# Deeper one-hot ring with half-precision key columns, and the one-hots of a group built together ahead of the scan

A Trainium2 kernel in raw Bass, reviewed for correctness before it was run.

## The reference

~~~python
import numpy as np
import jax
import jax.numpy as jnp
def _softmax(x, axis=-1):
    return jax.nn.softmax(x, axis=axis)
def _gelu(x):
    return jax.nn.gelu(x, approximate=True)
def _silu(x):
    return jax.nn.silu(x)
def _sigmoid(x):
    return jax.nn.sigmoid(x)
def _layernorm(x, axis=-1, eps=1e-05):
    m = jnp.mean(x, axis=axis, keepdims=True)
    v = jnp.var(x, axis=axis, keepdims=True)
    return (x - m) / jnp.sqrt(v + eps)
def _scatter_add(tgt, idx, src, axis=0):
    return tgt.at[idx].add(src)
def _segment_sum(src, seg, n):
    return jax.ops.segment_sum(src, seg, n)
kernel_name = 'mk_gnn_resnorm_d2_gnn_r32_619fd0'
def setup_inputs(seed: int=0):
    np.random.seed(seed)
    _w = jnp.asarray
    def _rec_inputs():
        import jax
        import jax.numpy as jnp
        _gk = jax.random.key(seed)
        x = -0.000202 + 1 * jax.random.normal(jax.random.fold_in(_gk, 1), (3125, 128), jnp.float32)
        src = jax.random.randint(jax.random.fold_in(_gk, 2), (100000,), 0, 3125, jnp.int32)
        dst = jax.random.randint(jax.random.fold_in(_gk, 3), (100000,), 0, 3125, jnp.int32)
        _o = jnp.argsort(dst, stable=True)
        src = src[_o]
        dst = dst[_o]
        edge_weight = jax.random.uniform(jax.random.fold_in(_gk, 13), (100000,), jnp.float32, 0.0, 1)
        return (x, src, dst, edge_weight)
    x, src, dst, edge_weight = _rec_inputs()
    def _L0_gnn_setup():
        import jax, jax.numpy as jnp
        import numpy as np
        N_NODES = 50000
        N_EDGES = 25000
        HID = 128
        key = jax.random.key(seed)
        ks = jax.random.split(key, 10)
        s_msg = 1.0 / np.sqrt(2 * HID + 1)
        s_u1 = 1.0 / np.sqrt(2 * HID)
        s_u2 = 1.0 / np.sqrt(HID)
        return {'z': jax.random.normal(ks[0], (N_NODES, HID), dtype=jnp.float32), 'edge_weight': jax.random.uniform(ks[1], (N_EDGES,), dtype=jnp.float32), 'edge_src': jax.random.randint(ks[2], (N_EDGES,), 0, N_NODES), 'edge_dst': jax.random.randint(ks[3], (N_EDGES,), 0, N_NODES), 'Wm': jax.random.normal(ks[4], (2 * HID + 1, HID), dtype=jnp.float32) * s_msg, 'bm': jax.random.normal(ks[5], (HID,), dtype=jnp.float32) * s_msg, 'W1': jax.random.normal(ks[6], (2 * HID, HID), dtype=jnp.float32) * s_u1, 'b1': jax.random.normal(ks[7], (HID,), dtype=jnp.float32) * s_u1, 'W2': jax.random.normal(ks[8], (HID, HID), dtype=jnp.float32) * s_u2, 'b2': jax.random.normal(ks[9], (HID,), dtype=jnp.float32) * s_u2}
    _L0_gnn_all = _L0_gnn_setup()
    _L0_gnn_in = {k: v for k, v in _L0_gnn_all.items() if k in ('Wm', 'bm', 'W1', 'b1', 'W2', 'b2')}
    del _L0_gnn_all
    def _L1_gnn_setup():
        import jax, jax.numpy as jnp
        import numpy as np
        N_NODES = 50000
        N_EDGES = 25000
        IN_CH, HID_CH, OUT_CH = (128, 256, 128)
        def _glorot(key, shape):
            fan_in, fan_out = (shape[1], shape[0])
            lim = float(np.sqrt(6.0 / (fan_in + fan_out)))
            return jax.random.uniform(key, shape, jnp.float32, -lim, lim)
        def _sage_conv(x, src, dst, Wl, bl, Wr, n_nodes):
            msg = x[src]
            agg = jax.ops.segment_sum(msg, dst, num_segments=n_nodes)
            deg = jax.ops.segment_sum(jnp.ones((src.shape[0],), x.dtype), dst, num_segments=n_nodes)
            mean = agg / jnp.maximum(deg, 1.0)[:, None]
            return mean @ Wl.T + bl + x @ Wr.T
        key = jax.random.key(seed)
        ks = jax.random.split(key, 8)
        x = jax.random.normal(ks[0], (N_NODES, IN_CH), jnp.float32)
        edge_index = jax.random.randint(ks[1], (2, N_EDGES), 0, N_NODES, jnp.int64)
        return {'x': x, 'edge_index': edge_index, 'W1l': _glorot(ks[2], (HID_CH, IN_CH)), 'b1l': jnp.zeros((HID_CH,), jnp.float32), 'W1r': _glorot(ks[3], (HID_CH, IN_CH)), 'W2l': _glorot(ks[4], (OUT_CH, HID_CH)), 'b2l': jnp.zeros((OUT_CH,), jnp.float32), 'W2r': _glorot(ks[5], (OUT_CH, HID_CH))}
    _L1_gnn_all = _L1_gnn_setup()
    _L1_gnn_in = {k: v for k, v in _L1_gnn_all.items() if k in ('W1l', 'b1l', 'W1r', 'W2l', 'b2l', 'W2r')}
    del _L1_gnn_all
    return {'x': x, 'src': src, 'dst': dst, 'edge_weight': edge_weight, 'L0_gnn_Wm': _L0_gnn_in['Wm'], 'L0_gnn_bm': _L0_gnn_in['bm'], 'L0_gnn_W1': _L0_gnn_in['W1'], 'L0_gnn_b1': _L0_gnn_in['b1'], 'L0_gnn_W2': _L0_gnn_in['W2'], 'L0_gnn_b2': _L0_gnn_in['b2'], 'L1_gnn_W1l': _L1_gnn_in['W1l'], 'L1_gnn_b1l': _L1_gnn_in['b1l'], 'L1_gnn_W1r': _L1_gnn_in['W1r'], 'L1_gnn_W2l': _L1_gnn_in['W2l'], 'L1_gnn_b2l': _L1_gnn_in['b2l'], 'L1_gnn_W2r': _L1_gnn_in['W2r']}
def reference(x, src, dst, edge_weight, L0_gnn_Wm, L0_gnn_bm, L0_gnn_W1, L0_gnn_b1, L0_gnn_W2, L0_gnn_b2, L1_gnn_W1l, L1_gnn_b1l, L1_gnn_W1r, L1_gnn_W2l, L1_gnn_b2l, L1_gnn_W2r):
    import jax
    import jax.numpy as jnp
    def _L0_gnn_ref(z, edge_weight, edge_src, edge_dst, Wm, bm, W1, b1, W2, b2):
        import jax, jax.numpy as jnp
        import numpy as np
        N_NODES = 50000
        N_EDGES = 25000
        HID = 128
        n, H = z.shape
        Wd, Ws, ww = (Wm[:H], Wm[H:2 * H], Wm[2 * H])
        msgs = z[edge_dst] @ Wd + z[edge_src] @ Ws + edge_weight[:, None] * ww[None, :] + bm
        agg = jax.ops.segment_max(msgs, edge_dst, num_segments=n)
        deg = jax.ops.segment_sum(jnp.ones_like(edge_weight), edge_dst, num_segments=n)
        agg = jnp.where(deg[:, None] > 0, agg, jnp.zeros((), dtype=z.dtype))
        W1a, W1b = (W1[:H], W1[H:])
        hidden = jax.nn.relu(z @ W1a + agg @ W1b + b1)
        return hidden @ W2 + b2
    def _L1_gnn_ref(x, edge_index, W1l, b1l, W1r, W2l, b2l, W2r):
        import jax, jax.numpy as jnp
        import numpy as np
        N_NODES = 50000
        N_EDGES = 25000
        IN_CH, HID_CH, OUT_CH = (128, 256, 128)
        def _glorot(key, shape):
            fan_in, fan_out = (shape[1], shape[0])
            lim = float(np.sqrt(6.0 / (fan_in + fan_out)))
            return jax.random.uniform(key, shape, jnp.float32, -lim, lim)
        def _sage_conv(x, src, dst, Wl, bl, Wr, n_nodes):
            msg = x[src]
            agg = jax.ops.segment_sum(msg, dst, num_segments=n_nodes)
            deg = jax.ops.segment_sum(jnp.ones((src.shape[0],), x.dtype), dst, num_segments=n_nodes)
            mean = agg / jnp.maximum(deg, 1.0)[:, None]
            return mean @ Wl.T + bl + x @ Wr.T
        src, dst = (edge_index[0], edge_index[1])
        n = x.shape[0]
        h = _sage_conv(x, src, dst, W1l, b1l, W1r, n)
        h = jax.nn.relu(h)
        out = _sage_conv(h, src, dst, W2l, b2l, W2r, n)
        return out
    edge_index = jnp.stack([src, dst])
    x = _layernorm(x + _L0_gnn_ref(x, edge_weight, src, dst, L0_gnn_Wm, L0_gnn_bm, L0_gnn_W1, L0_gnn_b1, L0_gnn_W2, L0_gnn_b2), axis=-1)
    x = _layernorm(x + _L1_gnn_ref(x, edge_index, L1_gnn_W1l, L1_gnn_b1l, L1_gnn_W1r, L1_gnn_W2l, L1_gnn_b2l, L1_gnn_W2r), axis=-1)
    return x
_drawn_inputs = setup_inputs
def setup_inputs(seed=0):
    import zlib
    import numpy as np
    out = dict(_drawn_inputs(seed))
    spreads = {'L1_gnn_b1l': (0.0, 0.1), 'L1_gnn_b2l': (0.0, 0.1)}
    factors = {'edge_weight': 8.0}
    for name, (base, spread) in spreads.items():
        noise = np.random.default_rng([zlib.crc32(name.encode()), seed]).standard_normal(out[name].shape)
        drawn = base * np.exp(spread * noise) if base else spread * noise
        out[name] = jnp.asarray(drawn.astype(out[name].dtype))
    for name, factor in factors.items():
        out[name] = (out[name] * factor).astype(out[name].dtype)
    return out
~~~

## The kernel before

This version passed the check below.

Parts that the change does not touch are left out, as marked.

~~~python
import concourse.bass as bass
from concourse import mybir
from contextlib import ExitStack
P = 128
N = 3125
F = 128
HID2 = 256
E = 100000
NT = -(-N // P)
LASTN = N - (NT - 1) * P
SB = 256
NS = -(-E // SB)
LASTE = E - (NS - 1) * SB
NG = -(-NS // 2)
BB = -(-NS // P)
BLAST = NS - (BB - 1) * P
EW = 2 * NG * SB
W = 13
COLS = NT * W
AW = N + W
AWORDS = NT * AW // 2
HR = 4
GR = 4
RAW = 5
MR = 2
WR = 2
RC = 16
XG = 4
NX = -(-NT // XG)
NODST = 4095
BIG = 1.7e38
EPS = 1e-5
SLACK = 32
NBL = -(-N // 512)
LATE = NT - 3
ROWS = 4
LOAD = 8
STEP = -(-P // ROWS)
OWN = tuple(range(STEP + 6, NG - 2, STEP))
MERGED = 22 * P
ORDER = (0, 1, 2, 3, 4, 5, 6)
PAIRS = [(t, min(2, NT - t)) for j in ORDER for t in range(4 * j, min(4 * j + 4, NT), 2)]
PAIR_STARTS = [t for t, m in PAIRS]
SOURCES = [h for t, m in PAIRS for h in range(t, t + m)]
CHUNKS = ((0, 4), (4, 8), (8, 12), (12, 16), (16, 19), (19, 22), (22, NT))
MOST = 18
CR = 8
WIDE = 8
PICKS = ((33, 19), (47, 33), (61, 47), (75, 61), (89, 75), (103, 89), (117, 103), (131, 117), (145, 131))
PICKED = tuple(g for g, _ in PICKS)
SPLITS = ((11, 0, 8), (13, 8, 16), (15, 16, 24), (16, 24, NT))
HOTS = 4
RAWS = 3
ROW = AW // 2
SPARE = 1185
FREE = 2 * SPARE
NODES = "a source node, which is below N"
STARTS = "a superbatch's first destination node, which is below N"
def size(t):
    return LASTN if t == NT - 1 else P
def last_group(t):
    return min(NG - 1, 8 * t + 9)
def turn(t):
    return NG if t == NT - 1 else last_group(t)
def span(j):
    return (512 * j, 512 * j + 512) if j < 5 else (2560, MERGED) if j == 5 else (MERGED, N)
def columns(j):
    return CHUNKS[j][0] * P, min(CHUNKS[j][1] * P, N)
def parts_of(j):
    t0, t1 = CHUNKS[j]
    whole = min(t1, NT - 1) - t0
    return [(t0, whole, P)] + ([(NT - 1, 1, LASTN)] if t1 == NT else [])
def plan():
    made = []
    for p in range(4):
        s = 32 * p + 38
        for q in range(p):
            made.append((s, p, 4 * q, 4 * q + 4, True))
            s += 2
        s = max(s, 32 * p + 49)
        for j in range(p + 1):
            made.append((s, j, 4 * p, 4 * p + 4, j == 0))
# ... lines 83 to 95 left out
PIECES = plan()
LOADS = [c for c, p in enumerate(PIECES) if p[4]]
DEGREES = [(32 * p + 61 + i, p, 9 * i, min(9 * i + 9, NT)) for p in range(4) for i in range(3)]
DEGREES += [(174, 4, 0, 8), (175, 4, 8, 16), (176, 4, 16, NT), (188, 5, 0, NT), (NG + 3, 6, 0, NT)]
DEGREE_SLOTS = [k for k, _, _, h1 in DEGREES if h1 == NT]
DRAIN = ((NG + 2, 0, 4), (NG + 5, 4, 8), (NG + 6, 8, 12), (NG + 8, 12, 18), (NG + 9, 18, LATE))
def landings(g):
    return sum(0 if i in PICKED else 4 - (i in OWN) for i in range(g % GR, g + 1, GR))
def hots(k):
    return [(i, h) for i, (g, a) in enumerate(PICKS) if a <= k < g
            for h in range(NT * (k - a) // (g - a), NT * (k - a + 1) // (g - a))]
def supers(g):
    return range(2 * g, min(2 * g + 2, NS))
def edges(g):
    return len(supers(g)) * SB
def gnn_kernel(nc, x, src, dst, w, Wm, bm, W1, b1, W2, b2, W1lT, b1l, W1rT, W2lT, b2l, W2rT, out):
    f32, i32, bf16, f16, f32r = mybir.dt.float32, mybir.dt.int32, mybir.dt.bfloat16, mybir.dt.float16, mybir.dt.float32r
    ALU, ACT = mybir.AluOpType, mybir.ActivationFunctionType
    def dram(name, shape, dt=f32):
        return nc.dram_tensor(name, shape, dt, kind="Internal").ap()
# ... lines 116 to 127 left out
    with ctx:
        def sb(name, shape, dt=f32):
            return ctx.enter_context(nc.sbuf_tensor(name, shape, dt))
        def sem(name):
            return ctx.enter_context(nc.semaphore(name))
        def carve(base, *shapes):
            at, views = 0, []
            for dt, *dims in shapes:
                words = 1
                for d in dims:
                    words *= d
                words = -(-words // 2) if dt in (bf16, f16) else words
                v = base[:, at:at + words]
                v = v if dt == f32 else v.bitcast(dt)
                n = 1
                for d in dims:
                    n *= d
                v = v[:, 0:n]
                if len(dims) == 2:
                    v = v.rearrange("p (a b) -> p a b", b=dims[1])
                if len(dims) == 3:
                    v = v.rearrange("p (a b c) -> p a b c", b=dims[1], c=dims[2])
                if len(dims) == 4:
                    v = v.rearrange("p (a b c d) -> p a b c d", b=dims[1], c=dims[2], d=dims[3])
                at += words
                views.append(v)
            assert at <= base.shape[1], (at, base.shape)
            return views
        ident = sb("ident", [P, P])
        ones_b = sb("ones_b", [P, P], bf16)
        first_n = sb("first_n", [P, 8], i32)
        eps = sb("eps", [P, 1])
        large = sb("large", [P, 1], i32)
        cols = sb("cols", [P, 5])
        b2_c = sb("b2_c", [P, F])
        ww9 = sb("ww9", [P, F], bf16)
        w1a, w1b, wc, w2 = (sb(n, [P, F]) for n in ("w1a", "w1b", "wc", "w2"))
        w1r = sb("w1r", [P, HID2])
        st = sb("st", [P, 2, 6])
        mv = sb("mv", [P, 2, 2])
        sd = sb("sd", [P, 2])
        rs = sb("rs", [P, 2])
        bm_c, b1_c, c0_c, b1l_c = cols[:, 0:1], cols[:, 1:2], cols[:, 2:3], cols[:, 3:5]
        node_c = sb("node_c", [P, NT])
        adj_at = -(-nc.sbuf_base // 32) * 32
        adj_w = sb("adj_w", [P, AWORDS])
        adj = adj_w[:, :].bitcast(bf16).rearrange("p (h n) -> p h n", n=AW)
        (xin, xT, zs_s, dst_i, src_i, w_s, dst_f, src_f, hi_i, hi_f, lo_f, rel, key_f, ends_f, key3_f, key2_f, res,
         wp_s, mask_s, io_i, num_i, num_f, dn_i, dn_f, bad, over, wd, wdT, ww_row, ww_res, ww_p, none_s, count_e, all_i) = carve(
            adj_w,
            (f32, NT, F), (f32, NT * P), (f32, NT, F),
            (i32, BB, SB), (i32, BB, SB), (f32, BB, SB), (f32, BB, SB), (f32, BB, SB), (i32, BB, SB), (f32, BB, SB),
            (f32, BB, SB), (f32, BB, SB), (f32, BB, SB), (f32, BB, SB), (f32, BB, SB), (f32, BB, P), (f32, BB, SB),
            (bf16, 3, BB, SB), (bf16, BB, SB),
            (i32, 512), (i32, BB), (f32, BB), (i32, BB), (f32, BB), (f32, 6, BB), (f32, 5), (f32, F), (f32, F),
            (f32, F), (f32, F), (bf16, 3, F), (bf16, 2), (f32, BB), (i32, NT))
        high_at, low_at = ROW - 2 * F, ROW - F
        zs_raw = adj_w.rearrange("p (h n) -> p h n", n=ROW)[:, :, low_at:ROW]
        zs_r = [nc.alloc_sbuf_tensor_at(f"zs_r{n}", [P, (h1 - h0) * ROW], f32r, offset=adj_at + 4 * h0 * ROW)[:, :]
                .rearrange("p (h n) -> p h n", n=ROW) for n, (_, h0, h1) in enumerate(SPLITS)]
        zs_high = [z[:, :, high_at:low_at] for z in zs_r]
        zs_low = [z[:, :, low_at:ROW] for z in zs_r]
        def spare(row, rows):
            return adj_w.rearrange("p (h n) -> p h n", n=ROW)[:, row:row + rows, SPARE:SPARE + P]
        keys = [spare(4 * i, 4) for i in range(2)]
        hot_r = [nc.alloc_sbuf_tensor_at(f"hot_r{i}", [P, 4 * ROW], f32r, offset=adj_at + 32 * ((ROW * (8 + 4 * i) + SPARE) // 8))[:, :]
                 .rearrange("p (h n) -> p h n", n=ROW)[:, :, 0:P] for i in range(HOTS)]
        AREA = 15776
        area_at = -(-nc.sbuf_base // 32) * 32
        area = sb("area", [P, AREA])
        (aggT, xr0, xTt, _, tmp, hT, pt, zr, xr1, edge,
         src_n, lo_n, key_n, key3_n, key2_n, gring, hot_l, hot_d, hot_x, S, St, mask, sel, i_key, i_hi, i_rel, quad, raw_w) = carve(
            area,
            (f32, AW), (f32, F), (f32, P), (bf16, P), (f32, P), (f32, P), (bf16, 3, F), (f32, 2, P), (f32, P), (bf16, WR, 512),
            (i32, 2, NS), (f32, 2, NS), (f32, 2, NS), (bf16, 2, 2 * NG), (bf16, NS + 1),
            (f32, GR * 4, F),
            (bf16, HR, 2, P), (bf16, HR, 2, COLS), (bf16, HR, NT + 1),
            (f32, 2, 512), (f32, 512), (bf16, MR, 512), (f32, 2, 2, 2, W),
            (f16, COLS + 1), (bf16, NT + 1), (bf16, W + 1), (bf16, 4, 3 * F), (f32, 1024))
        raw_l = raw_w.rearrange("p (a b) -> p a b", b=512)
        far = [aggT[:, FREE + 256 * i:FREE + 256 * i + 256].bitcast(bf16).rearrange("p (a e) -> p a e", e=P) for i in range(RAWS)]
        quads = quad, raw_w[:, 0:6 * F].bitcast(bf16).rearrange("p (a b) -> p a b", b=3 * F)
        own = raw_w[:, 6 * F:8 * F].rearrange("p (a f) -> p a f", f=F)
        ws = quad.rearrange("p a b -> p (a b)").bitcast(f32)[:, 0:F]
        def raw(g):
            return aggT[:, 512 * g:512 * g + 512] if g < 3 else raw_l[:, g - 3, :]
        wp9 = edge[0:9]
        d0_r = edge[64:65].bitcast(i32).rearrange("p a b -> p (a b)")
        own_r = edge[96:97].bitcast(i32)
        def strips(j):
            a, b = span(j)
            n = 3 if j == 6 else 4
            return n, (b - a) // n
        def degree_rows(j):
            if j < 4:
                at = 24 * ROW + (SPARE if j < 3 else ROW - P)
                return adj_w[:, at:at + P]
            at = 6 * F if j == 5 else 7 * F
            return raw_w[:, at:at + F]
        (_, x1_0, b2b, _, w1l, w2_0, gparts, late, zrT, hB, w2_1, sc_0, sc_1, x1_1) = carve(
            area,
            (f32, AW), (f32, 2, 2, F), (f32, F), (f32, 512), (f32, HID2), (f32, HID2),
            (bf16, NT, 3 * F), (bf16, NT - 20, 3 * F), (f32, 2, 512), (f32, 2, 2, 512), (f32, HID2), (f32, 512),
            (f32, 512), (f32, 2, 2, F))
        G_AT = AW + 5 * F + 512 + 2 * HID2
        RING_AT = G_AT + NT * 3 * F // 2
        def rounded(name, shape, at):
            return nc.alloc_sbuf_tensor_at(name, shape, f32r, offset=-(-(area_at + 4 * at) // 32) * 32)
        g_most = rounded("g_most", [P, MOST, 2, F], G_AT)
        g_few = rounded("g_few", [P, NT - MOST, 2, F], 0)
        counts = rounded("counts", [P, CR, 512], RING_AT)
        def g_of(h):
            n = SOURCES.index(h)
            return g_most[:, n] if n < MOST else g_few[:, n - MOST]
        def g_pair(n):
            t, m = PAIRS[n]
            at = SOURCES.index(t)
            return g_most[0:size(t), at:at + m] if at < MOST else g_few[0:size(t), at - MOST:at - MOST + m]
        w2lr, scT = (w2_0, w2_1), (sc_0, sc_1)
        def x1g(n):
            return (x1_0, x1_1)[n % 4 // 2][:, n % 2]
        def part(h):
            return gparts[:, h, :] if h < 20 else late[:, h - 20, :]
        def x_rows(t):
            return (xr0, xr1)[t % 2]
        zr_last = gparts[:, 20:22, :].rearrange("p a b -> p (a b)").bitcast(f32)[:, 0:HID2].rearrange("p (a b) -> p a b", b=P)
        def zr_of(t):
            return zr_last if t == NT - 1 else zr
        hT_last = gparts[:, NT - 2, :].bitcast(f32)[:, 0:F]
        def hid(t):
            return hT_last if t == NT - 1 else hT
        (_, ev0, yv0, st2, mv2, sd2, rs2) = carve(
            area, (f32, (NT - MOST) * 2 * F + 8), (f32, 512), (f32, 4, F), (f32, 2, 4, 6), (f32, 2, 4, 2), (f32, 2, 4), (f32, 2, 4))
        (_, yv1, ev1) = carve(area, (f32, G_AT - 2 * HID2 - 512), (f32, 4, F), (f32, 512))
        ev, yv = (ev0, ev1), (yv0, yv1)
        def rx(j):
            return (x1_0, x1_1)[j % 2].rearrange("p a b f -> p (a b) f")
        (q_idx, q_mask, q_wp, q_on, q_rows, q_S, q_carry, q_out, node_i, node, q_dst_i, q_dst, q_junk, q_acc, q_cnt, q_has, q_scl,
         q_end, q_e, q_x, q_xT, q_a, q_aT, q_h, q_y, q_o, q_r, q_wd, q_w1l, q_w2l, q_w2r, q_bm, q_b2l, q_one) = carve(
            adj_w,
            (i32, 2), (bf16, SB), (bf16, SB), (f32, SB), (f32, 2, F), (f32, SB), (f32, 1), (f32, 2, P), (i32, NT), (f32, NT),
            (i32, SB), (f32, SB), (f32, 2 * NT, SB), (f32, 2, NT), (f32, 2, NT), (f32, NT), (f32, NT),
            (i32, NT), (f32, F), (f32, F), (f32, P), (f32, F), (f32, P), (f32, 2, P), (f32, F), (f32, F), (f32, F),
            (f32, F), (f32, HID2), (f32, 2, F), (f32, 2, F), (f32, F), (f32, F), (f32, P))
        bank = [ctx.enter_context(nc.psum_tensor(f"bank{i}", [P, 512], f32)) for i in range(8)]
# ... lines 273 to 324 left out
        IN, LANDED = 96, 32
        PE_RUN, ACT_RUN, DVE_RUN = 2 * NS, NS, 3 * NS + 1
        PE_TILE, ACT_TILE, DVE_TILE = (5, 3, 0), (4, 2, 1), (7, 2, 5)
        DVE_COUNT = 3 * NS + 5
# ... lines 329 to 341 left out
        def tiled(table, t, m):
            return table[t * P:(t + m) * P, :].rearrange("(t p) f -> p t f", p=P)
        def slots(k, off):
            return k - off if 0 <= k - off < NG else None
        def tiles(k, off, late=0):
            return [t for t in range(NT) if turn(t) + off + (late if t >= NT - 2 else 0) == k]
        def last_tile(k, off, late):
            return [t for t in range(NT) if turn(t) + off + (late if t == NT - 1 else 0) == k]
        SLOTS = NG + 5 + 17
# ... lines 351 to 362 left out
        LAST = len(CHUNKS)
        @block.sync
        def _(sp):
# ... lines 366 to 424 left out
            def usual():
# ... lines 426 to 467 left out
                def load_key(i):
# ... lines 469 to 471 left out
                    row = src[512 * g:512 * g + 512].rearrange("(o a e) -> o a e", o=1, e=P)
                    sp.dma_start(keys[i % 2].bitcast(i32), row.broadcast_to([P, 4, P])).then_inc(l_key, 16)
                def load_sources():
                    sp.wait_ge(wc_sb, 1)
# ... lines 476 to 478 left out
                sp.wait_ge(zs_st, 16 * NX)
                for k in range(NG + 5):
                    if 2 <= k < NG:
                        load_edges(k)
                    if k == 9:
# ... lines 484 to 499 left out
                sp.wait_ge(made, NS)
                sp.wait_ge(picked, NG)
                sp.wait_ge(t_ps, NG)
                sp.wait_ge(x1_st, 32 * 20)
                for i, (a, b) in enumerate(((0, 8), (8, 16), (16, 20))):
# ... lines 505 to 666 left out
        def _(act):
# ... lines 668 to 729 left out
            def usual():
                starts = []
                def adjacent(g):
                    for s in supers(g):
                        if s % RC == 0:
                            starts[:] = nc.values_load_multi_w_load_instructions(
# ... lines 736 to 777 left out
                def key_to_float(i):
                    act.wait_ge(l_key, 16 * (i + 1))
                    nc.scalar.copy(keys[i % 2], keys[i % 2].bitcast(i32)).then_inc(key_float, 1)
                def distance(i, h):
                    u = NT * i + h
# ... lines 783 to 800 left out
                for k in range(SLOTS):
                    if k == 3:
                        copy_raw(4)
                    if slots(k, 2) is not None:
                        adjacent(k - 2)
                    if slots(k, 1) is not None:
                        messages(k - 1)
                    for n, (at, h0, h1) in enumerate(SPLITS):
# ... lines 809 to 897 left out
        def _(pool):
# ... lines 899 to 905 left out
            def gathers(g):
# ... lines 907 to 912 left out
                elif g >= GR:
                    pool.wait_ge(t_ps, g - GR + 1)
                for s in supers(g):
                    for u in range(1 if g in OWN and s % 2 else 2):
                        pool.indirect_dma_start(gring[:, g % GR * 4 + s % 2 * 2 + u, :], None, x if g < RAW else zs_d[0:N, :],
                                                bass.IndirectOffsetOnAxis(ap=first_n[:, 2 * s + u:2 * s + u + 1] if g < 2 else src_n[:, u, s:s + 1], axis=0)).then_inc(landed[g % GR], 16)
            for g in range(RAW):
                gathers(g)
            pool.wait_ge(zs_st, 16 * NX)
            def usual():
                for g in range(RAW, NG):
                    gathers(g)
                def cast(u):
# ... lines 926 to 938 left out
            def general():
                pool.wait_ge(q_begin, 16 * 6)
                nc.gpsimd.iota(node_i[:, :], pattern=[[P, NT]], base=0, channel_multiplier=1).then_inc(q_noded, 1)
                def run(q, i, table, loads):
                    pool.wait_ge(q_in[q], i * IN + loads)
                    pool.sem_inc(q_noted, 1)
                    for u in range(2):
                        pool.indirect_dma_start(q_rows[:, u, :], None, table,
                                                bass.IndirectOffsetOnAxis(ap=q_idx[:, u:u + 1], axis=0)).then_inc(q_got[q], 16)
                def runs(q, table):
# ... lines 949 to 953 left out
                def ends(q, free):
                    for t in range(NT):
                        if t:
                            pool.wait_ge(q_dve, free(t))
                        pool.indirect_dma_start(q_e[:, :], None, run_d[0:NS * SB, :],
                                                bass.IndirectOffsetOnAxis(ap=q_end[:, t:t + 1], axis=0)).then_inc(q_ends[q], 16)
                runs(0, zs_d[0:N, :])
# ... lines 961 to 970 left out
        def _(dve):
# ... lines 972 to 994 left out
            dve.wait_ge(l_src, 48)
            link(nc.vector.tensor_scalar(hi_i[:, :, :], src_i[:, :, :], 7, None, ALU.logical_shift_right))
            nc.vector.tensor_copy(hi_f[:, :, :], hi_i[:, :, :])
            dve.wait_ge(dst_f_ready, 1)
# ... lines 999 to 1046 left out
            nc.vector.scalar_tensor_tensor(bad[:, 5, :].unsqueeze(2), first, 2.0 * SLACK, num_f[:, :].unsqueeze(2), ALU.subtract, ALU.is_gt)
            link(nc.vector.tensor_scalar(over[0:1, 2:3], dst_f[0:1, 0, 0:1], 0.0, None, ALU.is_gt))
            nc.vector.tensor_tensor(bad[:, 4, :], bad[:, 0, :], count_e[:, :], ALU.is_gt)
            link(nc.vector.tensor_scalar(bad[:, 0, :], bad[:, 0, :], float(W - 1), None, ALU.is_gt))
            nc.vector.tensor_reduce(over[:, 0:1], bad[:, :, 0:BB - 1], mybir.AxisListType.XY, ALU.add)
            link(nc.vector.tensor_reduce(over[0:BLAST, 1:2], bad[0:BLAST, :, BB - 1:BB], mybir.AxisListType.XY, ALU.add))
            link(nc.vector.tensor_reduce(over[:, 3:4], over[:, 0:3], mybir.AxisListType.X, ALU.add))
            nc.vector.tensor_scalar(over[:, 3:4], over[:, 3:4], 1.0, None, ALU.min).then_inc(bad_ready, 1)
            dve.wait_ge(bad_ps, 1)
            nc.vector.tensor_copy(large[0:1, 0:1], bank[4][0:1, 0:1]).then_inc(large_ready, 1)
# ... lines 1057 to 1060 left out
            def usual():
                def one_hots(s):
                    if s >= HR:
                        dve.wait_ge(ae_ps, s - HR + 2)
                    r = s % HR
                    for u in range(2):
                        nc.vector.tensor_scalar(hot_l[:, r, u, :], i_key[:, 0:P], lo_n[:, u, s:s + 1], None, ALU.is_equal)
                        nc.vector.tensor_scalar(hot_d[:, r, u, :], i_key[:, 0:COLS], key_n[:, u, s:s + 1], None, ALU.is_equal)
                    nc.vector.tensor_scalar(hot_x[:, r, 0:NT], i_hi[:, 0:NT], key2_n[:, s:s + 1], None, ALU.is_equal).then_inc(made, 1)
                def pick(g):
                    if g >= 2:
# ... lines 1072 to 1075 left out
                def scan(g):
                    n = edges(g)
                    dve.wait_ge(t_ps, g + 1)
                    dve.wait_ge(l_mask[g % MR], 16 * (g // MR + 1))
                    if g:
                        dve.wait_ge(scanned, g)
                    nc.vector.tensor_tensor_scan(S[:, g % 2, 0:n], mask[:, g % MR, 0:n], (G_BANK if g in PICKED else T_BANK[g % 2])[:, 0:n],
                                                 S[:, (g + 1) % 2, 511:512] if g else 0.0, ALU.min, ALU.max).then_inc(scanned, 1)
                def add_piece(c, j, first):
                    a, b = span(j)
                    acc, made_by = aggT[:, a:b], (bank[0] if j == 6 else L_BANK)
                    dve.wait_ge(piece_ps, c + 1)
                    if c:
                        dve.wait_ge(acc_sb, c)
                    if first:
                        nc.vector.tensor_copy(acc, made_by[:, 0:b - a]).then_inc(acc_sb, 1)
                    else:
                        nc.vector.tensor_tensor(acc, made_by[:, 0:b - a], acc, ALU.add).then_inc(acc_sb, 1)
                def degree_row(j):
                    n, w = strips(j)
                    dve.wait_ge(deg_ps, j + 1)
                    if j in (1, 2, 6):
                        dve.wait_ge(scale_st, 16 * j)
                    nc.vector.tensor_scalar(degree_rows(j)[0:32 * n, 0:w], L_BANK[0:32 * n, 0:w], 1.0, None, ALU.max).then_inc(deg_sb, 1)
                def scale_from(j):
                    n, w = strips(j)
                    dve.wait_ge(deg_sb, j + 1)
                    rows = degree_rows(j)[0:32 * n, 0:w]
                    nc.vector.reciprocal(rows, rows).then_inc(scale_sb, 1)
                def stats(t):
                    k = size(t)
                    y = tmp[0:k, :]
                    dve.wait_ge(o_ps, t + 1)
                    if t:
                        dve.wait_ge(parts_sb, t)
                    nc.vector.tensor_tensor(y, M0[0:k, 2 * P:2 * P + F], x_rows(t)[0:k, :], ALU.add).then_inc(y_sb, 1)
                    dve.wait_ge(y_sb, t + 1)
                    link(nc.vector.tensor_tensor(y, y, b2_c[0:k, :], ALU.add))
                    link(nc.vector.bn_stats(st[0:k, 0, :], y))
                    nc.vector.bn_aggr(mv[0:k, 0, :], st[0:k, 0, :]).then_inc(var_sb, 1)
                def normed(t):
                    k = size(t)
                    dve.wait_ge(sd_sb, t + 1)
                    link(nc.vector.reciprocal(rs[0:k, 0:1], sd[0:k, 0:1]))
                    nc.vector.tensor_scalar(hid(t)[0:k, :], tmp[0:k, :], mv[0:k, 0, 0:1], rs[0:k, 0:1], ALU.subtract, ALU.mult).then_inc(x1_sb, 1)
                def three_parts(t):
                    k = size(t)
                    p, rest = (pt[0:k] if t < NT - 2 else part(t)[0:k, :].rearrange("p (a f) -> p a f", f=F)), tmp[0:k, :]
                    if t >= NT - 2:
                        dve.wait_ge(ae_ps, NS)
                    dve.wait_ge(x1_sb, t + 1)
                    link(nc.vector.tensor_copy(p[:, 0, :], hid(t)[0:k, :]))
                    link(nc.vector.tensor_tensor(rest, hid(t)[0:k, :], p[:, 0, :], ALU.subtract))
                    link(nc.vector.tensor_copy(p[:, 1, :], rest))
                    nc.vector.tensor_tensor(p[:, 2, :], rest, p[:, 1, :], ALU.subtract).then_inc(parts_sb, 1)
                def low_part(n, h0, h1):
                    dve.wait_ge(zs_high_sb, n + 1)
                    k = size(h0)
                    nc.vector.tensor_tensor(zs_low[n][0:k], zs_raw[0:k, h0:h1, :], zs_high[n][0:k].bitcast(f32), ALU.subtract).then_inc(zs_low_sb, 1)
                for k in range(SLOTS):
                    hot = supers(k - 1) if slots(k, 1) is not None else ()
                    for s in hot[:1]:
                        one_hots(s)
                    if k < NG:
                        scan(k)
                    for c, s, j, h0, h1, _ in pieces(k, 1) + pieces(k):
                        if (s if j == 5 else s + (h1 - h0) // 2 - 1) == k:
                            add_piece(c, j, j not in [p[1] for p in PIECES[:c]])
                    if slots(k, 1) is not None:
                        pick(k - 1)
                    for s in hot[1:]:
                        one_hots(s)
                    for t in tiles(k, 9):
                        three_parts(t)
                    for t in tiles(k, 8):
                        normed(t)
                    for t in tiles(k, 6):
                        stats(t)
                    if k in DEGREE_SLOTS[:6]:
                        degree_row(DEGREE_SLOTS.index(k))
                    if k - 1 in DEGREE_SLOTS[:6]:
                        scale_from(DEGREE_SLOTS.index(k - 1))
                    for n, (at, h0, h1) in enumerate(SPLITS):
                        if at == k:
                            low_part(n, h0, h1)
                    if k == NG + 10:
                        add_piece(len(PIECES), 6, True)
                        degree_row(6)
                        scale_from(6)
                def mean(i):
                    j = ORDER[i]
                    n = width(j)
                    dve.wait_ge(l1_ps, i + 1)
                    dve.wait_ge(l_sc[i % 2], 16 * (i // 2 + 1))
                    dve.wait_ge(acc_sb, len(PIECES) + 1)
                    m = aggT[:, 512 * j:512 * j + n]
                    link(nc.vector.tensor_tensor(m, bank[i % 3][:, 0:n], m, ALU.add))
                    nc.vector.tensor_tensor(m, m, scT[i % 2][:, 0:n], ALU.mult).then_inc(mean_sb, 1)
                def joined(i):
                    n = width(ORDER[i])
                    dve.wait_ge(h1_ps, i + 1)
                    dve.wait_ge(l_zr, 16 * (i + 1))
                    if i >= 2:
                        dve.wait_ge(gr_ps, pairs_of(i - 2)[-1] + 1)
                    dve.wait_ge(zr_ps, NT)
                    for a in range(2):
                        last = nc.vector.tensor_tensor(hB[:, i % 2, a, 0:n], bank[3 + a][:, 0:n], zrT[:, a, 0:n], ALU.add)
                    last.then_inc(h1_pre, 1)
                def split(n):
                    t, m = PAIRS[n]
                    k = size(t)
                    b = bank[5 + n % 3][0:k, 0:m * HID2].rearrange("p (t f) -> p t f", f=HID2)
                    a = x1g(n)[0:k, 0:m, :]
                    dve.wait_ge(l_x1[n % 4], 16 * (n // 4 + 1))
                    dve.wait_ge(g_high, n + 1)
                    high = g_pair(n)[:, :, 0, :].bitcast(f32)
                    nc.vector.tensor_tensor(g_pair(n)[:, :, 1, :], b[:, :, 0:F], high, ALU.subtract).then_inc(g_sb, 1)
                    nc.vector.tensor_tensor(a, b[:, :, F:2 * F], a, ALU.add).then_inc(r_sb, 1)
                def cast(u):
                    j, i = divmod(u, NT)
                    a, b = columns(j)
                    if u >= CR:
                        dve.wait_ge(l2_step, u - CR + 1)
                    else:
                        dve.wait_ge(gr_ps, len(PAIRS))
                    nc.vector.tensor_copy(counts[0:size(SOURCES[i]), u % CR, 0:b - a], adj[0:size(SOURCES[i]), SOURCES[i], a:b]).then_inc(cast_dve, 1)
                mean(0)
                for j in range(NBL + 1):
                    if j + 1 < NBL:
                        mean(j + 1)
                    if j < NBL:
                        joined(j)
# ... lines 1208 to 1268 left out
            def general():
# ... lines 1270 to 1274 left out
                def run(q, i):
                    at = dve_at(q) + 1
                    dve.wait_ge(q_pe, i * 2 + (pe_at(q) + 1))
                    dve.wait_ge(q_dve, i * 3 + at)
                    nc.vector.tensor_scalar(q_on[:, :], q_mask[:, :], 0.0, None, ALU.is_gt).then_inc(q_dve, 1)
                    dve.wait_ge(q_dve, i * 3 + (at + 1))
                    m, op0, op1 = (q_mask, ALU.min, ALU.max) if q == 0 else (q_on, ALU.mult, ALU.add)
# ... lines 1282 to 1293 left out
                def count(i, n):
# ... lines 1295 to 1299 left out
                    for a, op in enumerate((ALU.is_le, ALU.is_lt)):
                        for t in range(NT):
                            last = nc.vector.tensor_scalar(q_junk[:, a * NT + t, 0:n], q_dst[:, 0:n], node[:, t:t + 1], None, op, ALU.add,
                                                           accum_out=q_acc[:, a, t:t + 1])
                    last.then_inc(q_dve, 1)
# ... lines 1305 to 1324 left out
                dve.wait_ge(q_dve, at + 1)
                nc.vector.tensor_scalar(q_has[:, :], q_scl[:, :], 1.0, None, ALU.min).then_inc(q_dve, 1)
                dve.wait_ge(q_dve, at + 2)
                nc.vector.tensor_scalar(q_scl[:, :], q_scl[:, :], 1.0, None, ALU.max).then_inc(q_dve, 1)
                dve.wait_ge(q_dve, at + 3)
                nc.vector.reciprocal(q_scl[:, :], q_scl[:, :]).then_inc(q_dve, 1)
                dve.wait_ge(q_dve, at + 4)
                nc.vector.tensor_tensor(q_scl[:, :], q_scl[:, :], q_has[:, :], ALU.mult).then_inc(q_dve, 1)
                for t in range(NT):
# ... lines 1334 to 1338 left out
                    dve.wait_ge(q_dve, at + 1)
                    nc.vector.tensor_scalar(q_a[0:k, :], q_a[0:k, :], q_has[0:k, t:t + 1], None, ALU.mult).then_inc(q_dve, 1)
                    dve.wait_ge(q_pe, pe_now + 5)
                    nc.vector.tensor_tensor(q_y[0:k, :], bank[4][0:k, 0:F], q_x[0:k, :], ALU.add).then_inc(q_dve, 1)
# ... lines 1343 to 1346 left out
                for t in range(NT):
                    k, at, pe_now = size(t), dve_at(2) - NT * 2 + 2 * t, pe_at(1) + PE_RUN + 3 * t
                    dve.wait_ge(q_ends[1], 16 * t + 16)
                    dve.wait_ge(q_tile[1], 48 * t + 16)
                    nc.vector.tensor_scalar(q_a[0:k, :], q_e[0:k, :], q_scl[0:k, t:t + 1], None, ALU.mult).then_inc(q_dve, 1)
                    dve.wait_ge(q_pe, pe_now + 3)
                    nc.vector.tensor_copy(q_o[0:k, :], bank[4][0:k, 0:F])
# ... lines 1354 to 1364 left out
        def _(pe):
# ... lines 1366 to 1460 left out
            def usual():
# ... lines 1462 to 1467 left out
                def adjacent(g):
                    for s in supers(g):
                        o, r, q = A_BANK[s % 2], s % HR, (s - 1) % HR
                        pe.wait_ge(made, s + 1)
                        if s >= 2:
# ... lines 1473 to 1480 left out
                    pe.wait_ge(st_sb, g + 1)
                    for s in supers(g):
                        o = A_BANK[s % 2]
                        for u in range(2):
# ... lines 1485 to 1498 left out
                def degree(j, h0, h1):
                    a, b = span(j)
                    if h0 == 0:
                        pe.wait_ge(ae_sb, NS if j == 6 else supers(last_group(b // P - 1))[-1] + 1)
                        pe.wait_ge(acc_sb, len([p for p in PIECES if p[0] < DEGREE_SLOTS[j]]))
                    n, w = strips(j)
# ... lines 1505 to 1510 left out
                def values(t):
                    k = size(t)
                    pe.wait_ge(xr_sb, t + 1)
                    pe.wait_ge(ae_sb, supers(last_group(t))[-1] + 1)
                    if t:
                        pe.wait_ge(y_sb, t)
# ... lines 1517 to 1548 left out
                def half_piece(c, j, h0, h1, at):
                    n = len([i for i in LOADS if i <= c]) - 1
                    if at == h0:
                        pe.wait_ge(l_quad[n % 2], 16 * (n // 2 + 1))
                        pe.wait_ge(ae_sb, supers(last_group(span(j)[1] // P - 1))[-1] + 1)
                        if c:
                            pe.wait_ge(acc_sb, c)
# ... lines 1556 to 1562 left out
                def pick_rows(i, h):
# ... lines 1564 to 1570 left out
                    for part_of in (zs_high[at], zs_low[at]):
                        last = nc.tensor.matmul(G_BANK.rearrange("p (a e) -> p a e", e=P), part_of[0:n, h - SPLITS[at][1], :], hot_r[u % HOTS][0:n],
                                                start=h == 0 and part_of is zs_high[at], stop=False)
                    last.then_inc(hot_used, 1)
                def drain_piece(h0, h1):
# ... lines 1576 to 1589 left out
                for k in range(SLOTS):
# ... lines 1591 to 1597 left out
                    if k == 3:
                        raw_T(4)
                    if 2 <= k < NG:
                        rows_T(k)
                    if slots(k, 2) is not None:
                        adjacent(k - 2)
                    if slots(k, 1) is not None:
                        products(k - 1)
                    for t in tiles(k, 11):
# ... lines 1607 to 1620 left out
                    for at, h0, h1 in DRAIN:
                        if at == k:
                            if h0 == 0:
                                pe.wait_ge(ae_sb, NS)
                                pe.wait_ge(scanned, NG)
                            drain_piece(h0, h1)
                    if k == NG + 10:
                        for n in (1, 2):
                            layer1(n, LATE, NT - 1)
                    if k == NG + 11:
                        pe.wait_ge(acc_sb, len(PIECES) + 1)
                        layer1(0, LATE, NT - 1)
# ... lines 1633 to 1691 left out
            def general():
# ... lines 1693 to 1726 left out
                for t in range(NT):
# ... lines 1728 to 1738 left out
                    for o, wt in ((bank[4][0:k, 0:F], q_w2l), (bank[4][0:k, F:2 * F], q_w2r)):
                        for a in range(2):
                            last = nc.tensor.matmul(o, q_h[:, a, 0:k], wt[:, a, :], start=a == 0, stop=a == 1 and wt is q_w2l)
                    last = nc.tensor.matmul(bank[4][0:k, F:2 * F], q_one[0:1, 0:k], q_b2l[0:1, :], start=False, stop=True)
                    last.then_inc(q_pe, 1)
                runs(2)
            by_shape(pe, usual, general)
_INS = ["x", "src", "dst", "edge_weight", "L0_gnn_Wm", "L0_gnn_bm", "L0_gnn_W1", "L0_gnn_b1", "L0_gnn_W2", "L0_gnn_b2",
        "L1_gnn_W1l", "L1_gnn_b1l", "L1_gnn_W1r", "L1_gnn_W2l", "L1_gnn_b2l", "L1_gnn_W2r"]
_TRANSPOSED = ["L1_gnn_W1l", "L1_gnn_W1r", "L1_gnn_W2l", "L1_gnn_W2r"]
def kernel(**inputs):
# ... lines 1750 to 1755 left out
    for name in _INS:
# ... lines 1757 to 1759 left out
        args.append(nc.dram_tensor(f"in_{name}_dram", a.shape, _mybir.dt.from_np(a.dtype), kind="ExternalInput").ap())
    args.append(nc.dram_tensor("out_0_dram", (N, F), _mybir.dt.float32, kind="ExternalOutput").ap())
# ... lines 1762 to 1765 left out
~~~

## The change

The one-hot ring that feeds the adjacency matmuls grows from four to five superbatches, so the Vector engine can build both superbatches of a group at the top of its slot, before `scan(k)`, without waiting for the adjacency matmul of the same slot. Room comes from keeping the per-edge scalar columns `lo_n` and `key_n` as f16. Their meaningful values are small integers that f16 holds exactly, and they are compared with the f16 iota `i_key`.

~~~diff
--- before.py
+++ after.py
@@ -18,9 +18,9 @@
 W = 13
 COLS = NT * W
 AW = N + W
 AWORDS = NT * AW // 2
-HR = 4
+HR = 5
 GR = 4
 RAW = 5
 MR = 2
 WR = 2
@@ -198,9 +198,9 @@
         (aggT, xr0, xTt, _, tmp, hT, pt, zr, xr1, edge,
          src_n, lo_n, key_n, key3_n, key2_n, gring, hot_l, hot_d, hot_x, S, St, mask, sel, i_key, i_hi, i_rel, quad, raw_w) = carve(
             area,
             (f32, AW), (f32, F), (f32, P), (bf16, P), (f32, P), (f32, P), (bf16, 3, F), (f32, 2, P), (f32, P), (bf16, WR, 512),
-            (i32, 2, NS), (f32, 2, NS), (f32, 2, NS), (bf16, 2, 2 * NG), (bf16, NS + 1),
+            (i32, 2, NS), (f16, 2, NS), (f16, 2, NS), (bf16, 2, 2 * NG), (bf16, NS + 1),
             (f32, GR * 4, F),
             (bf16, HR, 2, P), (bf16, HR, 2, COLS), (bf16, HR, NT + 1),
             (f32, 2, 512), (f32, 512), (bf16, MR, 512), (f32, 2, 2, 2, W),
             (f16, COLS + 1), (bf16, NT + 1), (bf16, W + 1), (bf16, 4, 3 * F), (f32, 1024))
@@ -1132,20 +1132,18 @@
                     dve.wait_ge(zs_high_sb, n + 1)
                     k = size(h0)
                     nc.vector.tensor_tensor(zs_low[n][0:k], zs_raw[0:k, h0:h1, :], zs_high[n][0:k].bitcast(f32), ALU.subtract).then_inc(zs_low_sb, 1)
                 for k in range(SLOTS):
-                    hot = supers(k - 1) if slots(k, 1) is not None else ()
-                    for s in hot[:1]:
-                        one_hots(s)
+                    if slots(k, 1) is not None:
+                        for s in supers(k - 1):
+                            one_hots(s)
                     if k < NG:
                         scan(k)
                     for c, s, j, h0, h1, _ in pieces(k, 1) + pieces(k):
                         if (s if j == 5 else s + (h1 - h0) // 2 - 1) == k:
                             add_piece(c, j, j not in [p[1] for p in PIECES[:c]])
                     if slots(k, 1) is not None:
                         pick(k - 1)
-                    for s in hot[1:]:
-                        one_hots(s)
                     for t in tiles(k, 9):
                         three_parts(t)
                     for t in tiles(k, 8):
                         normed(t)
~~~

## The check

The check is the build for the chip, then a run in the instruction-level simulator with its race detector on. The run must end, and the outputs must be finite and agree with the reference within bounds. The ways it can end:

A. it passes
B. a data race: two accesses to the same memory (SBUF, PSUM or DRAM) that nothing orders, a PSUM bank conflict among them
C. a semaphore race: a wait that different increments can meet, or an increment or clear that is not ordered with a wait and can change what the wait sees
D. deadlock or hang: instructions wait on each other for ever, whether the build finds the cycle, the simulator stops, or the run times out
E. NaN or inf turns up in an output or on the way
F. wrong values: finite, but they differ from the reference by more than the check allows
G. a read of memory that was never written or still holds another tile's data, or an access out of bounds
H. the build refuses the kernel: no space, an operand or instruction that the hardware rules do not allow, or a check of the builder such as low-precision accumulation
I. the chip stops the program with an error

## The review, before the run

**Space.** The first carve of `area` used 15775 of 15776 words. Two f16 columns save 2·391 = 782. `hot_l`, `hot_d` and `hot_x` grow by 128 + 325 + 13 = 466. The new total is 15459, so the assert holds.

**Ring and deadlock.** `one_hots(s)` waits `ae_ps >= s - HR + 2`. The +2 covers `hot_x`, which the next superbatch appears to read through `q = (s-1) % HR`. In slot k the later one is s = 2k-1, which now needs `ae_ps >= 2k-4`. That is exactly what s = 2k-2 needed before the change, at the same place ahead of `scan(k)`. PE supplies it in slot k-1 from `made` of slot k-2, so there is no cycle. `made` still totals NS = 391.

**Numerics and dtype.** `lo` is 0..127 and useful keys are 0..324, all exact in f16. Padded edges (`NODST`) should give keys near a thousand, which match nothing. The Trainium skill (DVE scalar operands) says [P,1] scalars are read at their own dtype, fp16 included. `key2_n` is already a bf16 scalar in the same kind of compare. The writers of `lo_n` and `key_n` are hidden, but the layout suggests converting copies from PSUM.

**Overlays.** This is the real risk. The later carve of the same `area` has fixed offsets, while everything after `lo_n` in the first carve moved.

| buffer | before | after |
|---|---|---|
| `gring` | 7736 | 6954 |
| `hot_l` | 9784 | 9002 |
| `hot_d` | 10296 | 9642 |
| `S` | 11648 | 11332 |
| `quad` | 13983 | 13667 |
| `raw_w` | 14751 | 14435 |

- `gparts` rows 0–19 (4802..8642) still cover only the key columns, `src_n` and `gring`. The waits on `made`, `picked` and `t_ps` fit. Safe.
- `hT_last` (9218..9346) moves from `gring` onto `hot_l`. `normed(24)` follows `o_ps`, which follows `ae_sb >= 391` in `values(24)`. Safe.
- `late` (9602..10562) now lies on `hot_l` and `hot_d`. `three_parts` waits `ae_ps >= NS`. The DMA rows needed such a guard already. Probably safe.
- `zrT` (10562..11586) now also covers `hot_x` and 254 words of `S`. PE finishes with `S` in slot NG, before the last adjacency of slot NG+1, so an adjacency guard is enough.
- `hB` is written only after `l1_ps`. Safe.
- `w2_1` (13634..13890) used to lie on `mask`, `sel` and `i_key`. It now covers the first 223 words of `quad`, so its DMA needs the last use of `quads[0]` to be over. Its guard is hidden. Doubtful.
- `sc_0` and `sc_1` lay on `quad` and `quads[1]` before and still do.
- `x1_1` (14914..15426) used to cover `raw_w` words 163..675, all inside `quads[1]`. It now covers words 479..991. That adds `own`, `degree_rows(5)` at 15203..15331, and, at 15331, `degree_rows(4)` and `degree_rows(6)`, whose 103 used columns occupy 15331..15434.

**Least trusted: `x1_1` against `degree_rows(6)`.** Before, the degree rows began at 15519, past the end of `x1_1`, so no ordering was needed. Now the load for pair n = 3, `x1_1[:, 1]` at 15170..15426, overlaps 95 of those columns on 96 partitions.

The Vector engine writes that row at `k == NG + 10` with `degree_row(6)` and `scale_from(6)`. A DMA counted by `scale_st` then reads it. The first x1 loads are a four-deep prefetch (`l_x1[n % 4]`). Their guards were written for `quads[1]` and the tile buffers, and `three_parts(24)` ends at NG+9, before that write.

Only a wait for `scale_st >= 112` would order the load after the store, or another wait that implies it. Its natural place is before the `sc` load for i = 5, long after pair 3. Even program order on the issuing queue would not order the two DMAs. The change adds no wait. A hidden guard could still save it.

Chances: A 35, B 52, C 2, D 2, E 2, F 3, G 1, H 3, I 0.
Forecast: B.

## The result

The version failed with a data race.

~~~text
RaceCondition: Single-core race (core 0)
WRITE(area) without proper synchronization with prior op READ(area) that updates scale_st to 112, but this WRITE only waited on scale_st >= 96. Both are SDMA packets (numbered per (queue, engine) ring, over the whole run, in the order their producers registered them): prior is packets on HWDGE queue of SP (qSPDynamicHW) engines 0,1,2 (#1229 on engine 0); current is packets on HWDGE queue of SP (qSPDynamicHW) engines 0,1,2,3,4,5,6,7,8,9,10,11,12,13,14,15 (#1233 on engine 0): the two DMAs spray these bytes over their engines differently (or the simulator does not know which engine moves which by [cut]
Prior Instruction I-6349 :  SP DMACopy wait:S[scale_sb]>=7 out=[dt.float32@scale_d_set+2816:[[103, 3], [1, 103]]] in=[dt.float32@area_set+15331:[[504832, 3], [1, 103]]] queue=qSPDynamicHW mode=Copy oob_is_err=True cce_op=AluOpType.bypass single_packet=False ant_dge_precooked=False  update:S[scale_st]+=16
Current Instruction I-6356 :  SP DMACopy out=[dt.float32@area_set+15170:[[15776, 128], [128, 2], [1, 128]]] in=[dt.float32@x1_d_set+98304:[[128, 128], [16384, 2], [1, 128]]] queue=qSPDynamicHW mode=Copy oob_is_err=True cce_op=AluOpType.bypass single_packet=False ant_dge_precooked=True  update:S[l_x13]+=16
~~~

## The repair

A later version passed the same check. Against the failing version:

~~~diff
--- before.py
+++ after.py
@@ -190,26 +190,26 @@
         def spare(row, rows):
             return adj_w.rearrange("p (h n) -> p h n", n=ROW)[:, row:row + rows, SPARE:SPARE + P]
         keys = [spare(4 * i, 4) for i in range(2)]
         hot_r = [nc.alloc_sbuf_tensor_at(f"hot_r{i}", [P, 4 * ROW], f32r, offset=adj_at + 32 * ((ROW * (8 + 4 * i) + SPARE) // 8))[:, :]
                  .rearrange("p (h n) -> p h n", n=ROW)[:, :, 0:P] for i in range(HOTS)]
         AREA = 15776
         area_at = -(-nc.sbuf_base // 32) * 32
         area = sb("area", [P, AREA])
         (aggT, xr0, xTt, _, tmp, hT, pt, zr, xr1, edge,
-         src_n, lo_n, key_n, key3_n, key2_n, gring, hot_l, hot_d, hot_x, S, St, mask, sel, i_key, i_hi, i_rel, quad, raw_w) = carve(
+         src_n, lo_n, key_n, key3_n, key2_n, gring, hot_l, hot_d, hot_x, S, St, mask, sel, i_key, i_hi, i_rel, quad, _, raw_w) = carve(
             area,
             (f32, AW), (f32, F), (f32, P), (bf16, P), (f32, P), (f32, P), (bf16, 3, F), (f32, 2, P), (f32, P), (bf16, WR, 512),
             (i32, 2, NS), (f16, 2, NS), (f16, 2, NS), (bf16, 2, 2 * NG), (bf16, NS + 1),
             (f32, GR * 4, F),
             (bf16, HR, 2, P), (bf16, HR, 2, COLS), (bf16, HR, NT + 1),
             (f32, 2, 512), (f32, 512), (bf16, MR, 512), (f32, 2, 2, 2, W),
-            (f16, COLS + 1), (bf16, NT + 1), (bf16, W + 1), (bf16, 4, 3 * F), (f32, 1024))
+            (f16, COLS + 1), (bf16, NT + 1), (bf16, W + 1), (bf16, 4, 3 * F), (f32, 316), (f32, 1024))
         raw_l = raw_w.rearrange("p (a b) -> p a b", b=512)
         far = [aggT[:, FREE + 256 * i:FREE + 256 * i + 256].bitcast(bf16).rearrange("p (a e) -> p a e", e=P) for i in range(RAWS)]
         quads = quad, raw_w[:, 0:6 * F].bitcast(bf16).rearrange("p (a b) -> p a b", b=3 * F)
         own = raw_w[:, 6 * F:8 * F].rearrange("p (a f) -> p a f", f=F)
         ws = quad.rearrange("p a b -> p (a b)").bitcast(f32)[:, 0:F]
         def raw(g):
             return aggT[:, 512 * g:512 * g + 512] if g < 3 else raw_l[:, g - 3, :]
         wp9 = edge[0:9]
         d0_r = edge[64:65].bitcast(i32).rearrange("p a b -> p (a b)")
~~~

## Which parts matter

Each of these was run through the same check:

- only the part of the repair at lines 199 to 199 (from `src_n, lo_n, key_n, key3_n, key2_n, gring, hot_l, hot_d, hot_x, S, St,`) of the failing version: was refused by the build ("ValueError: not enough values to unpack (expected 29, got 28) /   line 1760, in kernel: gnn_kernel(nc, *args) /   line 198, in gnn_kernel: (aggT, xr0, xTt, _, tmp, hT, pt, zr, xr1, edge,")
- only the part of the repair at lines 206 to 206 (from `(f16, COLS + 1), (bf16, NT + 1), (bf16, W + 1), (bf16, 4, 3 * F), (f32`) of the failing version: was refused by the build ("ValueError: too many values to unpack (expected 28) /   line 1760, in kernel: gnn_kernel(nc, *args) /   line 198, in gnn_kernel: (aggT, xr0, xTt, _, tmp, hT, pt, zr, xr1, edge,")

## Why

**The fault.** Several carves name the same tensor `area`, each with its own offsets. Of these the change alters only the first: `lo_n` and `key_n` become f16, and `HR` goes from 4 to 5.

The f16 columns free 2·391 = 782 words. The deeper rings take 128 + 325 + 13 = 466. Everything after `hot_x` therefore moves down by 316 words, and `raw_w` goes from 14751 to 14435.

`degree_rows(6)` is not carved on its own. It is `raw_w[:, at:at + F]` with `at` equal to `7 * F`, or 896, so it moves from 15647 to 15331. The second carve did not move: `x1_1` still covers 14914..15426. Before the change the degree rows in `raw_w` began at 15519, past the end of `x1_1`, so nothing had to order the two. Afterwards 95 of the 103 columns of the last row lie under `x1_1[:, 1]`.

**How the message comes about.**
- The prior access reads `area_set+15331:[[504832, 3], [1, 103]]`. The step 504832 is 32·15776, so this is partitions 0, 32 and 64 of `degree_rows(6)`. The write goes to `scale_d_set+2816`, and 2816 is `MERGED`. It is the seventh scale store and brings `scale_st` to 16·7 = 112.
- The current access writes `area_set+15170`, two blocks of 128 per partition, which is 15170..15426. Its source `x1_d_set+98304` is 6·128·128, so tile 6. `PAIRS[3]` starts at tile 6, `x1g(3)` is `x1_1[:, 1]`, and the semaphore `l_x13` agrees.
- The store waits `S[scale_sb]>=7`. The seventh increment comes from `scale_from(6)`, after `degree_row(6)` ran `dve.wait_ge(scale_st, 16 * j)` with j = 6. That by itself would give SP the 96 in the message.
- Both DMAs are SP's. The load shows no wait of its own, and nothing makes it wait for the seventh store to finish reading. Sharing the queue does not help, because the store uses engines 0, 1, 2 and the load uses 0 to 15.

The Vector write of the row is ordered through `scale_sb`. What the tool reports open is the store's read.

**The repair.** An unnamed spacer `(f32, 316)` goes between `quad` and `raw_w`. It is exactly the lost shift, so `raw_w` returns to 14751 and `degree_rows(6)` to 15647..15750. The total is 15775 of 15776 words. The two DMAs no longer share a byte, so this cures the fault without adding a wait.

The two edited lines are one edit: a name `_` and its shape. Each alone was refused by the build, because names and shapes no longer matched in number. Those runs show that the lines need each other and say nothing more about the race.

**What is not at fault in itself.** The reordering of `one_hots` ahead of `scan` stays in the passing version, as do `HR = 5` and the f16 columns. The new places of `gring`, `hot_l`, `hot_d`, `S` and `quad` also stay, so they are not faults under this check. In particular `w2_1` over the head of `quad` passes.

**Not settled.** The tool reports the first race. Whether the load would also have raced with `own` (15203..15459 in the failing version) is unknown. A wait for `scale_st` at 112 before the load of pair 3 would order the reported pair, but it is not run.

## On a chip

It could do harm on a chip: the load may overwrite scale values of the last nodes before the store has read them, and `mean` would then multiply by wrong numbers with no error raised. The Trainium skill (DMA: Bandwidth & Descriptors) says nothing orders DMAs across the 16 engines and that issuing on one queue is no substitute for the completion semaphore. How often the load would win in practice is not shown by any run.

## The review in hindsight

The forecast was right, and so was the place. The deciding step was to work out both carves in words and list what moved. That produced "`x1_1` (14914..15426) used to cover `raw_w` words 163..675" against "It now covers words 479..991". It then asked, for the bytes that were new under `x1_1`, whether an old wait could exist: "Before, the degree rows began at 15519, past the end of `x1_1`, so no ordering was needed."

It also gave the exact missing value, "Only a wait for `scale_st >= 112` would order the load after the store", and discounted program order on the queue. The tool's addresses, pair and semaphore all match.

One small flaw is that it lists `own`, `degree_rows(4)` and `degree_rows(5)` among the new overlaps without clearing any of them. For `degree_rows(4)` and `degree_rows(5)`, the printed `dve.wait_ge(scale_st, 16 * j)` with j = 6 waits for 96, which covers the first six stores, and a load issued after SP's wait for `scale_sb` at 7 inherits it. Among the stores, that leaves the seventh open. That step would have sharpened the argument. Its doubt over `w2_1` was fair with the guard left out above; the passing version keeps that overlap.

## What to carry to other kernels

When two layouts share one buffer, resizing an early entry in one of them moves every later entry against the other. Recompute both sets of offsets and list each pair that newly overlaps, including views sliced from a moved buffer. Pairs that were disjoint before may have no ordering at all, so for each new overlap find the wait, old or new, that orders it after the completion of the last access to the old bytes, DMA stores included. If the space is not needed, padding can restore the old offset of the buffers behind it; the buffers that still moved need the same check.
